# A change to a kernel

A Trainium2 kernel in Tile for eight cores. Each change is traced through the code before it is run; then its result is given, and at the end why.

## The inputs

From the reference program:

~~~python
kernel_name = 'mk_seq_preln_d1_jaxref_r8_f33dcc'
~~~

The reference program's inputs, by name, type and shape, before any split over the cores:

~~~text
L0_attn_X: bfloat16 [1, 2048, 256]
L0_attn_ln_g: bfloat16 [256]
L0_attn_ln_b: bfloat16 [256]
L0_attn_Wq: bfloat16 [256, 256]
L0_attn_bq: bfloat16 [256]
L0_attn_Wk: bfloat16 [256, 256]
L0_attn_bk: bfloat16 [256]
L0_attn_Wv: bfloat16 [256, 256]
L0_attn_bv: bfloat16 [256]
L0_attn_Wo: bfloat16 [256, 256]
L0_attn_bo: bfloat16 [256]
L0_ffn_SU_ug: bfloat16 [256]
L0_ffn_SU_dp: bfloat16 [1024]
L0_ffn_Wscale_ug: bfloat16 [2048]
L0_ffn_Wscale_dp: bfloat16 [256]
L0_ffn_W_up: bfloat16 [1024, 256]
L0_ffn_W_gate: bfloat16 [1024, 256]
L0_ffn_W_down: bfloat16 [256, 1024]
~~~

## The kernel

This version passes the check below.

~~~python
import itertools
import numpy as np
import ml_dtypes
import concourse.bass as bass
from concourse import mybir
dt = mybir.dt
AF = mybir.ActivationFunctionType
ALU = mybir.AluOpType
AX = mybir.AxisListType
BF, F32, I32 = dt.bfloat16, dt.float32, dt.int32
G = [list(range(8))]
NEG = -1.0e9
EPS = 1e-5
MARGIN = 280.0
KEYS = 64
LMAX = 1e30
def _had(n):
    h = np.array([[1.0]], np.float32)
    while h.shape[0] < n:
        h = np.block([[h, h], [h, -h]])
    return h
def _blk(a):
    return a.reshape(2, 128, 256).transpose(1, 0, 2).reshape(128, 512)
_CW = {}
NC0 = 128 * 3 + 2
def _consts():
    p = np.arange(128)
    tri = np.where(p[:, None] > p[None, :], NEG, 0.0)
    hm = np.zeros((128, 2), np.float32)
    for h in range(2):
        hm[32 * h:32 * h + 32, h] = 1.0
    half = np.concatenate([np.eye(128)[:, 64 * (r % 2):64 * (r % 2) + 64] for r in range(8)], 1)
    parts = [
        ("ident", np.eye(128)),
        ("tri", tri),
        ("maskq", np.concatenate([tri.T[:, 0:64]] * 2, 1)),
        ("hm", hm),
        ("H", _blk(_had(256) / 16.0)),
        ("Hp", _had(128)),
        ("Hn", -_had(128)),
        ("half", half),
    ]
    off = 0
    for n, a in parts:
        _CW[n] = (off, off + a.shape[1])
        off += a.shape[1]
    return np.concatenate([a for _, a in parts], 1).astype(np.float32).astype(ml_dtypes.bfloat16)
def input_shard_spec():
    ax = ("core_a", "core_b", "hbm")
    return {
        "L0_attn_Wq": (None, ax),
        "L0_attn_Wk": (None, ax),
        "L0_attn_Wv": (None, ax),
        "L0_attn_bq": (ax,),
        "L0_attn_bk": (ax,),
        "L0_attn_bv": (ax,),
        "L0_ffn_W_up": (ax, None),
        "L0_ffn_W_gate": (ax, None),
        "L0_ffn_W_down": (ax, None),
        "L0_ffn_Wscale_dp": (ax,),
    }
def kernel(tc, ins, outs):
    nc = tc.nc
    V, A, T, P, SY = nc.vector, nc.scalar, nc.tensor, nc.gpsimd, nc.sync
    I = {k.split("_", 1)[1]: v for k, v in ins.items()}
    out = outs[0]
    cdram = nc.inline_tensor(_consts(), name="consts")
    ncw = cdram.shape[1] - 512
    eng = mybir.EngineType
    with (
        tc.tile_pool(name="sb", bufs=1) as sb,
        tc.tile_pool(name="wk", bufs=2) as wk,
        tc.tile_pool(name="pp", bufs=4) as pp,
        tc.tile_pool(name="psS", bufs=2, space=bass.MemoryType.PSUM) as psS,
        tc.tile_pool(name="psA", bufs=1, space=bass.MemoryType.PSUM) as psA,
        tc.tile_pool(name="psM", bufs=3, space=bass.MemoryType.PSUM) as psM,
    ):
        def m(shape, d, name):
            return psM.tile(shape, d, name=name, tag="m")
        def cc(n, a=None, b=None):
            o, e = _CW[n]
            return cst[:, o + (a or 0): (e if b is None else o + b)]
        def gather(dst, src):
            with tc.collective(replica_groups=G, shared_outs=[dst], sems=1) as cl:
                (r,) = cl.sems
                inc = cl.remote_dma_broadcast_einops(dst, src, remote_sem=r, repeat="R p f -> S p R f")
                cl.wait_inc(r, inc, acquire=[dst])
        pid = SY.partition_id()
        xs = sb.tile([128, 2, 256], BF, name="xs")
        xr = I["attn_X"][0].rearrange("(c r j) d -> r c j d", c=4, r=8)
        for t in range(2):
            SY.dma_start(xs[:, t, :], xr[bass.ds(pid, 1), 2 * t:2 * t + 2].rearrange("r c j d -> (r c) j d"))
        cst = sb.tile([128, ncw], BF, name="cst")
        A.dma_start(cst[:, 0:NC0], cdram[:, 0:NC0])
        wqk = sb.tile([128, 2, 2, 128], BF, name="wqk")
        brow = sb.tile([1, 2, 128], BF, name="brow")
        V.memset(wqk[:], 0.0)
        V.memset(brow[:], 0.0)
        V.memset(brow[:, 1, 0:64].rearrange("o (g r) -> o g r", r=32)[:, :, 16:17], 1.0)
        for i, n in enumerate("qk"):
            for h in range(2):
                A.dma_start(wqk[:, i, :, 32 * h:32 * h + 16],
                            I[f"attn_W{n}"][:, 16 * h:16 * h + 16].rearrange("(k p) c -> p k c", p=128))
        gb = sb.tile([128, 2, 2], BF, name="gb")
        A.dma_start(gb[:, 0, :], I["attn_ln_g"].rearrange("(k p) -> p k", p=128))
        A.dma_start(gb[:, 1, :], I["attn_ln_b"].rearrange("(k p) -> p k", p=128))
        for i, n in enumerate("qk"):
            SY.dma_start(brow[:, i, 0:64].rearrange("o (h r) -> o h r", h=2)[:, :, 0:16],
                         I[f"attn_b{n}"].rearrange("(o h r) -> o h r", o=1, h=2))
        wv = sb.tile([128, 2, 32], BF, name="wv")
        SY.dma_start(wv[:], I["attn_Wv"].rearrange("(k p) c -> p k c", p=128))
        bv = sb.tile([1, 32], BF, name="bv")
        SY.dma_start(bv[:], I["attn_bv"].rearrange("(o c) -> o c", o=1))
        SY.dma_start(cst[:, NC0:ncw], cdram[:, NC0:ncw])
        hs = sb.tile([128, 64], BF, name="hs")
        wsu = sb.tile([128, 2, 1], BF, name="wsu")
        wn = sb.tile([128, 2, 256], BF, name="wn")
        wsd = sb.tile([32, 1], BF, name="wsd")
        wd = sb.tile([32, 1024], BF, name="wd")
        su = sb.tile([128, 2], BF, name="su")
        sd = sb.tile([128, 8], BF, name="sd")
        x4 = sb.tile([64, 4, 256], BF, name="x4")
        bob = sb.tile([64, 256], BF, name="bob")
        wo = sb.tile([128, 2, 256], BF, name="wo")
        SY.dma_start(wsu[:], I["ffn_Wscale_ug"].rearrange("(g r p) -> p g r", g=2, r=8)[:, :, bass.ds(pid, 1)])
        SY.dma_start(wn[:, 0, :], I["ffn_W_up"][:, :])
        SY.dma_start(wn[:, 1, :], I["ffn_W_gate"][:, :])
        SY.dma_start(su[:], I["ffn_SU_ug"].rearrange("(k p) -> p k", p=128))
        SY.dma_start(wd[:], I["ffn_W_down"][:, :])
        SY.dma_start(wsd[:], I["ffn_Wscale_dp"].rearrange("(p o) -> p o", o=1))
        SY.dma_start(sd[:], I["ffn_SU_dp"].rearrange("(k p) -> p k", p=128))
        SY.dma_start(bob[:], I["attn_bo"].rearrange("(o d) -> o d", o=1).to_broadcast([64, 256]))
        SY.dma_start(x4[:].unsqueeze(1), xr[bass.ds(pid, 1)].rearrange("r c j d -> j r c d"))
        SY.dma_start(hs[:].unsqueeze(1), cdram[:, ncw:ncw + 512].rearrange("p (r n) -> p r n", r=8)[:, bass.ds(pid, 1), :])
        SY.dma_start(wo[:], I["attn_Wo"].rearrange("(k p) d -> p k d", p=128))
        warm = sb.tile([128, 512], BF, name="warm")
        onesr = sb.tile([1, 128], BF, name="onesr")
        onec = sb.tile([128, 1], BF, name="onec")
        gbf = sb.tile([128, 2, 2], F32, name="gbf")
        bcol = sb.tile([128, 4], F32, name="bcol")
        hmf = sb.tile([128, 2], F32, name="hmf")
        bvb = sb.tile([128, 32], F32, name="bvb")
        nb = sb.tile([128, 2, 256], BF, name="nb")
        xnT = sb.tile([128, 2, 2, 2, 64], BF, name="xnT")
        xa = [sb.tile([128, 8, 2, 64], BF, name=f"xa{c}") for c in range(2)]
        xa23 = sb.tile([128, 8, 2, 2, 64], BF, name="xa23")
        mhalf = sb.tile([128, 1], F32, name="mhalf")
        qT = [sb.tile([128, 512], BF, name=f"qT{c}") for c in range(4)]
        kT = [sb.tile([128, 2, 512], BF, name=f"kT{c}") for c in range(4)]
        va = [sb.tile([128, 4, 2, 32], BF, name=f"va{c}") for c in range(4)]
        cm = [sb.tile([128, 4, 128], BF, name=f"cm{c}") for c in range(4)]
        kz = sb.tile([128, 2, KEYS], BF, name="kz")
        xb = sb.tile([64, 4, 256], F32, name="xb")
        flg = sb.tile([128, 4, 8], F32, name="flg")
        ans = [sb.tile([128, 8, 32], BF, name=f"an{c}") for c in range(4)]
        rcv = [sb.tile([128, 8, 32], BF, name=f"rcv{c}") for c in range(4)]
        flall = sb.tile([128, 8, 2], BF, name="flall")
        wall = sb.tile([128, 8, 768], BF, name="wall")
        oall = [sb.tile([64, 8, 256], BF, name=f"oall{c}") for c in range(4)]
        def tok(c, k):
            return xa[c][:, :, k, :] if c < 2 else xa23[:, :, c - 2, k, :]
        def clear(c):
            P.memset(va[c][:], 0.0)
            P.memset(va[c][:, :, :, 16:17], 1.0)
            P.memset(cm[c][:], 0.0)
        mvs = [sb.tile([128, 2], F32, name=f"mv{t}") for t in range(2)]
        rss = [sb.tile([128, 1], F32, name=f"rs{t}") for t in range(2)]
        def stats(t):
            st = wk.tile([128, 6], F32, name="st")
            V.bn_stats(st[:], xs[:, t, :])
            V.bn_aggr(mvs[t][:], st[:])
            ve = wk.tile([128, 1], F32, name="ve")
            V.tensor_scalar(ve[:], mvs[t][:, 1:2], 1.0 + EPS, EPS * EPS, ALU.mult, ALU.add)
            P.tensor_tensor(rss[t][:], ve[:], mhalf[:], ALU.pow)
        def own(t):
            V.tensor_scalar(nb[:, t, :], xs[:, t, :], mvs[t][:, 0:1], rss[t][:], ALU.subtract, ALU.mult)
            pt = m([128, 2, 2, 64], BF, "pt")
            for k in range(2):
                T.transpose(pt[:, k].rearrange("p c n -> p (c n)"), nb[:, t, 128 * k:128 * k + 128], cc("ident"))
            for k in range(2):
                V.tensor_scalar(xnT[:, t, :, k, :], pt[:, k], gbf[:, 0, k:k + 1], gbf[:, 1, k:k + 1], ALU.mult, ALU.add)
            if t == 0:
                with tc.collective(replica_groups=G, shared_outs=[xa[0][:], xa[1][:]], sems=2) as cl:
                    for c in range(2):
                        inc = cl.remote_dma_broadcast_einops(
                            xa[c][:].rearrange("p R k n -> p R (k n)"), xnT[:, 0, c].rearrange("p k n -> p (k n)"),
                            remote_sem=cl.sems[c], repeat="R p f -> S p R f")
                    for c in range(2):
                        cl.wait_inc(cl.sems[c], inc, acquire=[xa[c][:]])
            else:
                gather(xa23[:].rearrange("p R c k n -> p R (c k n)"), xnT[:, 1].rearrange("p c k n -> p (c k n)"))
        def biases():
            pb_ = m([128, 34], F32, "pbias")
            for i in range(2):
                T.matmul(pb_[:, i:i + 1], lhsT=brow[:, i, :], rhs=onesr[:, 0:1], start=True, stop=True)
            T.matmul(pb_[:, 2:34], lhsT=onesr[:], rhs=bv[:], start=True, stop=True)
            V.tensor_copy(bcol[:, 0:1], pb_[:, 0:1])
            V.tensor_copy(hmf[:], cc("hm"))
            V.tensor_scalar(bcol[:, 2:4], hmf[:], pb_[:, 1:2], None, ALU.mult)
            V.tensor_copy(bvb[:], pb_[:, 2:34])
        def proj_mm(c):
            pq = m([128, 512], F32, "pq")
            for k in range(2):
                T.matmul(pq[:], lhsT=wqk[:, 0, k, :], rhs=tok(c, k), start=k == 0, stop=k == 1)
            pk = m([128, 512], F32, "pk")
            for k in range(2):
                T.matmul(pk[:], lhsT=wqk[:, 1, k, :], rhs=tok(c, k), start=k == 0, stop=k == 1)
            return pq, pk
        def proj_evac(c, ps):
            pq, pk = ps
            V.tensor_scalar(qT[c][:], pq[:], bcol[:, 0:1], None, ALU.add)
            if c == 0:
                for h in range(2):
                    A.activation(kz[:, h], pk[:, 0:KEYS], AF.Identity, bias=bcol[:, 2 + h:3 + h], scale=hmf[:, h:h + 1])
            for h in range(2):
                if c == 0:
                    A.activation(kT[c][:, h], pk[:], AF.Identity, bias=bcol[:, 2 + h:3 + h], scale=hmf[:, h:h + 1])
                else:
                    V.tensor_scalar(kT[c][:, h], pk[:], hmf[:, h:h + 1], bcol[:, 2 + h:3 + h], ALU.mult, ALU.add)
        def proj_max(c):
            mx = wk.tile([128, 4, 2], F32, name="mx")
            pm = m([128, 4, 2, KEYS], F32, "pm")
            for j in range(4):
                first = c == 0 and j == 0
                T.matmul(pm[:, j], lhsT=qT[c][:, 128 * j:128 * j + 128], rhs=kz[:], start=True, stop=not first)
                if first:
                    T.matmul(pm[:, j].rearrange("p h n -> p (h n)"), lhsT=cc("ident"), rhs=cc("maskq"), start=False, stop=True)
            V.tensor_reduce(mx[:], pm[:], axis=AX.X, op=ALU.max)
            V.tensor_scalar(cm[c][:, :, 0:64].rearrange("p j (h r) -> p j h r", h=2)[:, :, :, 16], mx[:], -1.0, -MARGIN,
                            ALU.mult, ALU.add)
        def proj_shift(c):
            ps = m([128, 4, 128], F32, "ps")
            for j in range(4):
                T.matmul(ps[:, j, :], lhsT=cm[c][:, j, :], rhs=cc("ident"), start=True, stop=True)
            V.tensor_tensor(qT[c][:], ps[:].rearrange("p j n -> p (j n)"), qT[c][:], ALU.add)
        def project(c):
            ps = proj_mm(c)
            proj_evac(c, ps)
            yield
            yield
            proj_max(c)
            yield
            proj_shift(c)
            yield
            yield from values(c)
        def values(c):
            pv = m([128, 4, 32], F32, "pv")
            for j in range(4):
                for e in range(2):
                    po = pv[64 * e:64 * e + 64, j, :]
                    for k in range(2):
                        T.matmul(po, lhsT=tok(c, k)[:, 2 * j + e, :],
                                 rhs=wv[:, k, :], start=k == 0, stop=k == 1)
            V.tensor_tensor(va[c][:, :, :, 0:16], pv[:].rearrange("p j (h r) -> p j h r", h=2),
                            bvb[:].rearrange("p (h r) -> p h r", h=2).unsqueeze(1).to_broadcast([128, 4, 2, 16]), ALU.add)
            yield
        accs, Ss, prs = {}, {}, {}
        def span(c, kb):
            return max(0, 128 * (kb - 4 * c))
        def scores(c, kb):
            kc, kj, q0, diag = kb // 4, kb % 4, span(c, kb), kb >= 4 * c
            S = Ss[c, kb] = psS.tile([128, 2, 512], F32, name="S", tag="S")
            for h in range(2):
                T.matmul(S[:, h, q0:512], lhsT=kT[kc][:, h, 128 * kj:128 * kj + 128], rhs=qT[c][:, q0:512],
                         start=True, stop=not diag)
                if diag:
                    T.matmul(S[:, h, q0:q0 + 128], lhsT=cc("ident"), rhs=cc("tri"), start=False, stop=True)
        def exps(c, kb):
            q0 = span(c, kb)
            pr = prs[c, kb] = pp.tile([128, 2, 512], BF, name="pr")
            A.activation(pr[:, :, q0:512], Ss.pop((c, kb))[:, :, q0:512], AF.Exp, scale=0.25)
        def av(c, kb):
            kc, kj = kb // 4, kb % 4
            if kb == 0:
                accs[c] = psA.tile([128, 4, 2, 17], F32, name="acc", tag="acc")
                T.matmul(accs[c][:].rearrange("p j h r -> p (j h r)"), lhsT=warm[:, 0:128], rhs=warm[:, 0:136], start=True, stop=True)
            pr = prs.pop((c, kb))
            for j in range(max(0, kb - 4 * c), 4):
                for h in range(2):
                    T.matmul(accs[c][:, j, h, :], lhsT=pr[:, h, 128 * j:128 * j + 128], rhs=va[kc][:, kj, h, 0:17],
                             start=False, stop=True, skip_group_check=True)
            if kb == 4 * c + 3:
                rl = wk.tile([128, 4, 2], F32, name="rl")
                V.reciprocal(rl[:], accs[c][:, :, :, 16])
                for e in range(2):
                    V.tensor_tensor(ans[c][:].rearrange("p (j e) (h r) -> p j e h r", e=2, h=2)[:, :, e], accs[c][:, :, :, 0:16],
                                    rl[:].unsqueeze(3).to_broadcast([128, 4, 2, 16]), ALU.mult)
                V.tensor_scalar(flg[:, c].rearrange("p (s h) -> p s h", h=2), accs[c][:, :, :, 16], LMAX, None, ALU.is_le)
                send(c)
        def send(c):
            with tc.collective(replica_groups=G, shared_outs=[rcv[c][:]], sems=1) as cl:
                (r,) = cl.sems
                inc = cl.remote_dma_broadcast_einops(rcv[c][:], ans[c][:], remote_sem=r, rearrange="R p S f -> S p R f")
                cl.wait_inc(r, inc, acquire=[rcv[c][:]])
            if c == 3:
                fl = wk.tile([128, 2], BF, name="fl")
                V.tensor_reduce(fl[:, 0:1], flg[:].rearrange("p c s -> p (c s)"), axis=AX.X, op=ALU.min)
                V.tensor_copy(fl[:, 1:2], fl[:, 0:1])
                gather(flall[:], fl[:])
        def prep():
            wsuf = sb.tile([128, 2, 1], F32, name="wsuf")
            suf = sb.tile([128, 2], F32, name="suf")
            wdf = sb.tile([32, 1], F32, name="wdf")
            wsc = sb.tile([128, 2, 256], BF, name="wsc")
            wds = sb.tile([32, 1024], BF, name="wds")
            P.tensor_copy(wsuf[:], wsu[:])
            P.tensor_copy(suf[:], su[:])
            P.tensor_scalar(wdf[:], wsd[:], 1.0 / 64, 1.0, ALU.mult, ALU.mult)
            for g in range(2):
                P.tensor_scalar(wsc[:, g, :], wn[:, g, :], wsuf[:, g, :], 1.0, ALU.mult, ALU.mult)
            P.tensor_scalar(wds[:], wd[:], wdf[:], 1.0, ALU.mult, ALU.mult)
            P.tensor_tensor(xb[:], x4[:], bob[:].unsqueeze(1).to_broadcast([64, 4, 256]), ALU.add)
            mine = sb.tile([128, 768], BF, name="mine")
            yield
            pw = m([128, 2, 2, 128], BF, "pw")
            for k in range(2):
                for g in range(2):
                    T.transpose(pw[:, k, g, :], wsc[:, g, 128 * k:128 * k + 128], cc("ident"))
            wT = sb.tile([128, 2, 256], BF, name="wT")
            V.tensor_copy(wT[:], pw[:].rearrange("p k g n -> p k (g n)"))
            yield
            pd = m([128, 8, 32], BF, "pd")
            for j in range(8):
                T.transpose(pd[:, j, :], wds[:, 128 * j:128 * j + 128], cc("ident")[0:32, 0:32])
            wdt = sb.tile([128, 8, 32], BF, name="wdt")
            V.tensor_copy(wdt[:], pd[:])
            yield
            ph1 = m([128, 2, 256], F32, "ph1")
            for k in range(2):
                for j in range(2):
                    T.matmul(ph1[:, k, :], lhsT=cc("H", 256 * j + 128 * k, 256 * j + 128 * k + 128), rhs=wT[:, j, :],
                             start=j == 0, stop=j == 1)
            for k in range(2):
                V.tensor_scalar(mine[:, 256 * k:256 * k + 256], ph1[:, k, :], suf[:, k:k + 1], None, ALU.mult)
            yield
            ph = m([128, 8, 32], F32, "ph")
            h8 = _had(8)
            for i in range(8):
                for j in range(8):
                    T.matmul(ph[:, i, :], lhsT=cc("Hp" if h8[i, j] > 0 else "Hn"), rhs=wdt[:, j, :],
                             start=j == 0, stop=j == 7)
                if i % 2:
                    yield
            V.tensor_tensor(mine[:, 512:768].rearrange("p (i o) -> p i o", i=8), ph[:],
                            sd[:].unsqueeze(2).to_broadcast([128, 8, 32]), ALU.mult)
            gather(wall[:], mine[:])
        def tail(c):
            pa = m([128, 2, 64], F32, "pa")
            for k in range(2):
                T.matmul(pa[:, k, :], lhsT=rcv[c][:, 4 * k:4 * k + 4, :].rearrange("p r f -> p (r f)"), rhs=hs[:],
                         start=True, stop=True)
            aT = wk.tile([128, 2, 64], BF, name="aT")
            V.tensor_copy(aT[:], pa[:])
            yield
            px = m([64, 256], F32, "px")
            for k in range(2):
                T.matmul(px[:], lhsT=aT[:, k, :], rhs=wo[:, k, :], start=k == 0, stop=k == 1)
            x2 = wk.tile([64, 256], F32, name="x2")
            V.tensor_tensor(x2[:], px[:], xb[:, c, :], ALU.add)
            st = wk.tile([64, 6], F32, name="st2")
            V.bn_stats(st[:], x2[:])
            mv = wk.tile([64, 2], F32, name="mv2")
            V.bn_aggr(mv[:], st[:])
            ve = wk.tile([64, 1], F32, name="ve2")
            V.tensor_scalar(ve[:], mv[:, 1:2], EPS, None, ALU.add)
            rs = wk.tile([64, 1], F32, name="rs2")
            P.tensor_tensor(rs[:], ve[:], mhalf[0:64, :], ALU.pow)
            yield
            yield
            n = wk.tile([64, 256], BF, name="n")
            V.tensor_scalar(n[:], x2[:], mv[:, 0:1], rs[:], ALU.subtract, ALU.mult)
            yield
            pn = m([128, 2, 64], BF, "pn")
            for k in range(2):
                T.transpose(pn[:, k, :], n[:, 128 * k:128 * k + 128], cc("ident")[0:64, 0:64])
            u = wk.tile([128, 2, 64], BF, name="u")
            V.tensor_copy(u[:], pn[:])
            yield
            pg = m([128, 8, 64], F32, "pg")
            for i in range(8):
                for k in range(2):
                    T.matmul(pg[:, i, :], lhsT=wall[:, i, 256 * k + 128:256 * k + 256], rhs=u[:, k, :], start=k == 0, stop=k == 1)
            yield
            th = wk.tile([128, 8, 64], F32, name="th")
            A.activation(th[:], pg[:], AF.Tanh, scale=0.5)
            pup = m([128, 8, 64], F32, "pup")
            for i in range(8):
                for k in range(2):
                    T.matmul(pup[:, i, :], lhsT=wall[:, i, 256 * k:256 * k + 128], rhs=u[:, k, :], start=k == 0, stop=k == 1)
            z1 = wk.tile([128, 8, 64], F32, name="z1")
            V.scalar_tensor_tensor(z1[:], th[:], 1.0, pg[:], ALU.add, ALU.mult)
            yield
            z = wk.tile([128, 8, 64], BF, name="z")
            V.tensor_tensor(z[:], z1[:], pup[:], ALU.mult)
            yield
            po = m([64, 256], F32, "po")
            for i in range(8):
                T.matmul(po[:], lhsT=z[:, i, :], rhs=wall[:, :, 512 + 32 * i:544 + 32 * i], start=i == 0, stop=i == 7)
            os_ = wk.tile([64, 256], BF, name="os")
            V.tensor_tensor(os_[:], po[:], x2[:], ALU.add)
            gather(oall[c][:], os_[:])
            SY.dma_start(out[0, 512 * c:512 * c + 512].rearrange("(r j) d -> j r d", r=8), oall[c][:])
            yield
        def run(*gs):
            for _ in itertools.chain(*gs):
                pass
        def heat(n):
            if n:
                w = psA.tile([128, 512], F32, name="heat", tag="acc")
                for _ in range(n):
                    T.matmul(w[:], lhsT=warm[:, 0:128], rhs=warm[:], start=True, stop=True)
        with tc.manual_schedule(engines={eng.PE, eng.Activation, eng.DVE, eng.Pool}):
            V.memset(warm[:], 0.0)
            P.memset(mhalf[:], -0.5)
            P.memset(onesr[:], 1.0)
            P.memset(onec[:], 1.0)
            clear(0)
            heat(11)
            stats(0)
            stats(1)
            V.tensor_copy(gbf[:], gb[:])
            biases()
            own(0)
            own(1)
            clear(1)
            heat(3)
            a0 = proj_mm(0)
            proj_evac(0, a0)
            run(values(0))
            heat(3)
            proj_max(0)
            a1 = proj_mm(1)
            heat(2)
            proj_shift(0)
            proj_evac(1, a1)
            clear(2)
            clear(3)
            heat(2)
            steps = [(c, kb) for c in range(4) for kb in range(4 * c + 4)]
            fill = {n: [] for n in range(len(steps))}
            def put(g, *at):
                for n in at:
                    fill[n].append(g)
            def each(f, *a):
                f(*a)
                yield
            put(each(proj_max, 1), 0)
            put(each(proj_shift, 1), 1)
            put(values(1), 2)
            put(prep(), 2, 3, 4, 5, 6, 7, 8, 9, 10, 11)
            put(project(2), 5, 6, 7, 9, 10)
            put(tail(0), *range(11, 23))
            put(project(3), 16, 17, 18, 20, 21)
            put(tail(1), *range(21, 34))
            put(tail(2), *range(31, 40))
            scores(*steps[0])
            for n, (c, kb) in enumerate(steps):
                for g in fill[n]:
                    next(g, None)
                if n + 1 < len(steps):
                    scores(*steps[n + 1])
                exps(c, kb)
                if n:
                    av(*steps[n - 1])
            av(*steps[-1])
            run(*[g for n in fill for g in fill[n]], tail(3))
~~~

## The check

Each version is built for the chip and then run in the instruction-level simulator with its race detector on. The run must end, and the outputs must be finite and agree with the reference within bounds. A version can fail by a data race, a semaphore race, a deadlock, NaN or inf, wrong values, a read of memory that it has not written, or a refusal by the build. The simulator fills memory that was never written with NaN and refuses most reads of bytes that still belong to an earlier tile. Tile gives a tile its slot at its first write; tiles of one tag take their slots in the order in which the code first writes them, while other ready work may be reordered; a deadlock over slots is found when the kernel is built.

## Change 1, to the kernel above

~~~diff
--- before.py
+++ after.py
@@ -85,33 +85,27 @@
                 (r,) = cl.sems
                 inc = cl.remote_dma_broadcast_einops(dst, src, remote_sem=r, repeat="R p f -> S p R f")
                 cl.wait_inc(r, inc, acquire=[dst])
-        pid = SY.partition_id()
         xs = sb.tile([128, 2, 256], BF, name="xs")
         xr = I["attn_X"][0].rearrange("(c r j) d -> r c j d", c=4, r=8)
-        for t in range(2):
-            SY.dma_start(xs[:, t, :], xr[bass.ds(pid, 1), 2 * t:2 * t + 2].rearrange("r c j d -> (r c) j d"))
         cst = sb.tile([128, ncw], BF, name="cst")
-        A.dma_start(cst[:, 0:NC0], cdram[:, 0:NC0])
+        gb = sb.tile([128, 2, 2], BF, name="gb")
+        wraw = sb.tile([128, 3, 2, 32], BF, name="wraw")
+        braw = sb.tile([1, 3, 32], BF, name="braw")
+        with tc.manual_schedule(engines={eng.SP, eng.Activation}):
+            pid = SY.partition_id()
+            for t in range(2):
+                SY.dma_start(xs[:, t, :], xr[bass.ds(pid, 1), 2 * t:2 * t + 2].rearrange("r c j d -> (r c) j d"))
+            A.dma_start(cst[:, 0:NC0], cdram[:, 0:NC0])
+            A.dma_start(gb[:, 0, :], I["attn_ln_g"].rearrange("(k p) -> p k", p=128))
+            A.dma_start(gb[:, 1, :], I["attn_ln_b"].rearrange("(k p) -> p k", p=128))
+            for i, n in ((1, "k"), (0, "q")):
+                A.dma_start(wraw[:, i], I[f"attn_W{n}"].rearrange("(k p) c -> p k c", p=128))
+            for i, n in ((1, "k"), (0, "q"), (2, "v")):
+                SY.dma_start(braw[:, i, :], I[f"attn_b{n}"].rearrange("(o c) -> o c", o=1))
+            SY.dma_start(wraw[:, 2], I["attn_Wv"].rearrange("(k p) c -> p k c", p=128))
+        SY.dma_start(cst[:, NC0:ncw], cdram[:, NC0:ncw])
         wqk = sb.tile([128, 2, 2, 128], BF, name="wqk")
         brow = sb.tile([1, 2, 128], BF, name="brow")
-        V.memset(wqk[:], 0.0)
-        V.memset(brow[:], 0.0)
-        V.memset(brow[:, 1, 0:64].rearrange("o (g r) -> o g r", r=32)[:, :, 16:17], 1.0)
-        for i, n in enumerate("qk"):
-            for h in range(2):
-                A.dma_start(wqk[:, i, :, 32 * h:32 * h + 16],
-                            I[f"attn_W{n}"][:, 16 * h:16 * h + 16].rearrange("(k p) c -> p k c", p=128))
-        gb = sb.tile([128, 2, 2], BF, name="gb")
-        A.dma_start(gb[:, 0, :], I["attn_ln_g"].rearrange("(k p) -> p k", p=128))
-        A.dma_start(gb[:, 1, :], I["attn_ln_b"].rearrange("(k p) -> p k", p=128))
-        for i, n in enumerate("qk"):
-            SY.dma_start(brow[:, i, 0:64].rearrange("o (h r) -> o h r", h=2)[:, :, 0:16],
-                         I[f"attn_b{n}"].rearrange("(o h r) -> o h r", o=1, h=2))
-        wv = sb.tile([128, 2, 32], BF, name="wv")
-        SY.dma_start(wv[:], I["attn_Wv"].rearrange("(k p) c -> p k c", p=128))
-        bv = sb.tile([1, 32], BF, name="bv")
-        SY.dma_start(bv[:], I["attn_bv"].rearrange("(o c) -> o c", o=1))
-        SY.dma_start(cst[:, NC0:ncw], cdram[:, NC0:ncw])
         hs = sb.tile([128, 64], BF, name="hs")
         wsu = sb.tile([128, 2, 1], BF, name="wsu")
         wn = sb.tile([128, 2, 256], BF, name="wn")
@@ -193,22 +187,16 @@
             pb_ = m([128, 34], F32, "pbias")
             for i in range(2):
                 T.matmul(pb_[:, i:i + 1], lhsT=brow[:, i, :], rhs=onesr[:, 0:1], start=True, stop=True)
-            T.matmul(pb_[:, 2:34], lhsT=onesr[:], rhs=bv[:], start=True, stop=True)
+            T.matmul(pb_[:, 2:34], lhsT=onesr[:], rhs=braw[:, 2, :], start=True, stop=True)
             V.tensor_copy(bcol[:, 0:1], pb_[:, 0:1])
-            V.tensor_copy(hmf[:], cc("hm"))
             V.tensor_scalar(bcol[:, 2:4], hmf[:], pb_[:, 1:2], None, ALU.mult)
             V.tensor_copy(bvb[:], pb_[:, 2:34])
-        def proj_mm(c):
-            pq = m([128, 512], F32, "pq")
-            for k in range(2):
-                T.matmul(pq[:], lhsT=wqk[:, 0, k, :], rhs=tok(c, k), start=k == 0, stop=k == 1)
+        def proj_k(c):
             pk = m([128, 512], F32, "pk")
             for k in range(2):
                 T.matmul(pk[:], lhsT=wqk[:, 1, k, :], rhs=tok(c, k), start=k == 0, stop=k == 1)
-            return pq, pk
-        def proj_evac(c, ps):
-            pq, pk = ps
-            V.tensor_scalar(qT[c][:], pq[:], bcol[:, 0:1], None, ALU.add)
+            return pk
+        def evac_k(c, pk):
             if c == 0:
                 for h in range(2):
                     A.activation(kz[:, h], pk[:, 0:KEYS], AF.Identity, bias=bcol[:, 2 + h:3 + h], scale=hmf[:, h:h + 1])
@@ -217,6 +205,13 @@
                     A.activation(kT[c][:, h], pk[:], AF.Identity, bias=bcol[:, 2 + h:3 + h], scale=hmf[:, h:h + 1])
                 else:
                     V.tensor_scalar(kT[c][:, h], pk[:], hmf[:, h:h + 1], bcol[:, 2 + h:3 + h], ALU.mult, ALU.add)
+        def proj_q(c):
+            pq = m([128, 512], F32, "pq")
+            for k in range(2):
+                T.matmul(pq[:], lhsT=wqk[:, 0, k, :], rhs=tok(c, k), start=k == 0, stop=k == 1)
+            return pq
+        def evac_q(c, pq):
+            V.tensor_scalar(qT[c][:], pq[:], bcol[:, 0:1], None, ALU.add)
         def proj_max(c):
             mx = wk.tile([128, 4, 2], F32, name="mx")
             pm = m([128, 4, 2, KEYS], F32, "pm")
@@ -234,9 +229,9 @@
                 T.matmul(ps[:, j, :], lhsT=cm[c][:, j, :], rhs=cc("ident"), start=True, stop=True)
             V.tensor_tensor(qT[c][:], ps[:].rearrange("p j n -> p (j n)"), qT[c][:], ALU.add)
         def project(c):
-            ps = proj_mm(c)
-            proj_evac(c, ps)
-            yield
+            evac_q(c, proj_q(c))
+            yield
+            evac_k(c, proj_k(c))
             yield
             proj_max(c)
             yield
@@ -250,7 +245,7 @@
                     po = pv[64 * e:64 * e + 64, j, :]
                     for k in range(2):
                         T.matmul(po, lhsT=tok(c, k)[:, 2 * j + e, :],
-                                 rhs=wv[:, k, :], start=k == 0, stop=k == 1)
+                                 rhs=wraw[:, 2, k, :], start=k == 0, stop=k == 1)
             V.tensor_tensor(va[c][:, :, :, 0:16], pv[:].rearrange("p j (h r) -> p j h r", h=2),
                             bvb[:].rearrange("p (h r) -> p h r", h=2).unsqueeze(1).to_broadcast([128, 4, 2, 16]), ALU.add)
             yield
@@ -305,7 +300,7 @@
             wds = sb.tile([32, 1024], BF, name="wds")
             P.tensor_copy(wsuf[:], wsu[:])
             P.tensor_copy(suf[:], su[:])
-            P.tensor_scalar(wdf[:], wsd[:], 1.0 / 64, 1.0, ALU.mult, ALU.mult)
+            P.tensor_scalar(wdf[:], wsd[:], 1.0 / 32, 1.0, ALU.mult, ALU.mult)
             for g in range(2):
                 P.tensor_scalar(wsc[:, g, :], wn[:, g, :], wsuf[:, g, :], 1.0, ALU.mult, ALU.mult)
             P.tensor_scalar(wds[:], wd[:], wdf[:], 1.0, ALU.mult, ALU.mult)
@@ -344,7 +339,18 @@
             V.tensor_tensor(mine[:, 512:768].rearrange("p (i o) -> p i o", i=8), ph[:],
                             sd[:].unsqueeze(2).to_broadcast([128, 8, 32]), ALU.mult)
             gather(wall[:], mine[:])
+        def gate_up(dst, c0, lo, hi, u):
+            for i in range(lo, hi):
+                for k in range(2):
+                    T.matmul(dst[:, i - lo, :], lhsT=wall[:, i, 256 * k + c0:256 * k + c0 + 128], rhs=u[:, k, :],
+                             start=k == 0, stop=k == 1)
+        def down(po, zs, lo, hi):
+            for i in range(lo, hi):
+                T.matmul(po[:], lhsT=zs[:, i - lo, :], rhs=wall[:, :, 512 + 32 * i:544 + 32 * i], start=i == 0, stop=i == 7)
         def tail(c):
+            last = c == 3
+            hot = heat if last else (lambda n: None)
+            hot(6)
             pa = m([128, 2, 64], F32, "pa")
             for k in range(2):
                 T.matmul(pa[:, k, :], lhsT=rcv[c][:, 4 * k:4 * k + 4, :].rearrange("p r f -> p (r f)"), rhs=hs[:],
@@ -352,6 +358,7 @@
             aT = wk.tile([128, 2, 64], BF, name="aT")
             V.tensor_copy(aT[:], pa[:])
             yield
+            hot(1)
             px = m([64, 256], F32, "px")
             for k in range(2):
                 T.matmul(px[:], lhsT=aT[:, k, :], rhs=wo[:, k, :], start=k == 0, stop=k == 1)
@@ -361,41 +368,62 @@
             V.bn_stats(st[:], x2[:])
             mv = wk.tile([64, 2], F32, name="mv2")
             V.bn_aggr(mv[:], st[:])
-            ve = wk.tile([64, 1], F32, name="ve2")
-            V.tensor_scalar(ve[:], mv[:, 1:2], EPS, None, ALU.add)
             rs = wk.tile([64, 1], F32, name="rs2")
-            P.tensor_tensor(rs[:], ve[:], mhalf[0:64, :], ALU.pow)
+            P.tensor_scalar(rs[:], mv[:, 1:2], EPS, -0.5, ALU.add, ALU.pow)
+            yield
             yield
             yield
             n = wk.tile([64, 256], BF, name="n")
             V.tensor_scalar(n[:], x2[:], mv[:, 0:1], rs[:], ALU.subtract, ALU.mult)
             yield
+            hot(6)
             pn = m([128, 2, 64], BF, "pn")
             for k in range(2):
                 T.transpose(pn[:, k, :], n[:, 128 * k:128 * k + 128], cc("ident")[0:64, 0:64])
             u = wk.tile([128, 2, 64], BF, name="u")
             V.tensor_copy(u[:], pn[:])
             yield
-            pg = m([128, 8, 64], F32, "pg")
-            for i in range(8):
-                for k in range(2):
-                    T.matmul(pg[:, i, :], lhsT=wall[:, i, 256 * k + 128:256 * k + 256], rhs=u[:, k, :], start=k == 0, stop=k == 1)
-            yield
-            th = wk.tile([128, 8, 64], F32, name="th")
-            A.activation(th[:], pg[:], AF.Tanh, scale=0.5)
-            pup = m([128, 8, 64], F32, "pup")
-            for i in range(8):
-                for k in range(2):
-                    T.matmul(pup[:, i, :], lhsT=wall[:, i, 256 * k:256 * k + 128], rhs=u[:, k, :], start=k == 0, stop=k == 1)
-            z1 = wk.tile([128, 8, 64], F32, name="z1")
-            V.scalar_tensor_tensor(z1[:], th[:], 1.0, pg[:], ALU.add, ALU.mult)
-            yield
-            z = wk.tile([128, 8, 64], BF, name="z")
-            V.tensor_tensor(z[:], z1[:], pup[:], ALU.mult)
-            yield
-            po = m([64, 256], F32, "po")
-            for i in range(8):
-                T.matmul(po[:], lhsT=z[:, i, :], rhs=wall[:, :, 512 + 32 * i:544 + 32 * i], start=i == 0, stop=i == 7)
+            po = None
+            if last:
+                hot(1)
+                pg2 = psS.tile([128, 2, 512], F32, name="pg2", tag="S")
+                pu2 = psS.tile([128, 2, 512], F32, name="pu2", tag="S")
+                pgs = [pg2[:, f, 0:256].rearrange("p (i n) -> p i n", i=4) for f in range(2)]
+                pus = [pu2[:, f, 0:256].rearrange("p (i n) -> p i n", i=4) for f in range(2)]
+                sil = wk.tile([128, 2, 4, 64], BF, name="sil")
+                z = wk.tile([128, 2, 4, 64], BF, name="zl")
+                for f in range(2):
+                    gate_up(pgs[f], 128, 4 * f, 4 * f + 4, u)
+                    A.activation(sil[:, f], pgs[f], AF.Silu)
+                for f in range(2):
+                    gate_up(pus[f], 0, 4 * f, 4 * f + 4, u)
+                po = m([64, 256], F32, "po")
+                hot(2)
+                for f in range(2):
+                    V.tensor_tensor(z[:, f], sil[:, f], pus[f], ALU.mult)
+                    down(po, z[:, f], 4 * f, 4 * f + 4)
+            else:
+                pg = m([128, 8, 64], F32, "pg")
+                gate_up(pg[:, 0:4], 128, 0, 4, u)
+                yield
+                gate_up(pg[:, 4:8], 128, 4, 8, u)
+                yield
+                th = wk.tile([128, 8, 64], F32, name="th")
+                A.activation(th[:], pg[:], AF.Tanh, scale=0.5)
+                pup = m([128, 8, 64], F32, "pup")
+                gate_up(pup[:, 0:4], 0, 0, 4, u)
+                yield
+                z1 = wk.tile([128, 8, 64], F32, name="z1")
+                V.scalar_tensor_tensor(z1[:], th[:], 1.0, pg[:], ALU.add, ALU.mult)
+                gate_up(pup[:, 4:8], 0, 4, 8, u)
+                yield
+                z = wk.tile([128, 8, 64], BF, name="z")
+                V.scalar_tensor_tensor(z[:], z1[:], 0.5, pup[:], ALU.mult, ALU.mult)
+                yield
+                po = m([64, 256], F32, "po")
+                down(po, z[:, 0:4], 0, 4)
+                yield
+                down(po, z[:, 4:8], 4, 8)
             os_ = wk.tile([64, 256], BF, name="os")
             V.tensor_tensor(os_[:], po[:], x2[:], ALU.add)
             gather(oall[c][:], os_[:])
@@ -405,12 +433,14 @@
             for _ in itertools.chain(*gs):
                 pass
         def heat(n):
-            if n:
-                w = psA.tile([128, 512], F32, name="heat", tag="acc")
-                for _ in range(n):
-                    T.matmul(w[:], lhsT=warm[:, 0:128], rhs=warm[:], start=True, stop=True)
+            w = m([128, 512], F32, "heat")
+            for _ in range(n):
+                T.matmul(w[:], lhsT=warm[:, 0:128], rhs=warm[:], start=True, stop=True)
         with tc.manual_schedule(engines={eng.PE, eng.Activation, eng.DVE, eng.Pool}):
             V.memset(warm[:], 0.0)
+            V.memset(wqk[:], 0.0)
+            V.memset(brow[:], 0.0)
+            V.memset(brow[:, 1, 0:64].rearrange("o (g r) -> o g r", r=32)[:, :, 16:17], 1.0)
             P.memset(mhalf[:], -0.5)
             P.memset(onesr[:], 1.0)
             P.memset(onec[:], 1.0)
@@ -418,24 +448,32 @@
             heat(11)
             stats(0)
             stats(1)
+            for i in (1, 0):
+                A.copy(wqk[:, i, :, 0:64].rearrange("p k (h r) -> p k h r", h=2)[:, :, :, 0:16],
+                       wraw[:, i].rearrange("p k (h r) -> p k h r", h=2))
             V.tensor_copy(gbf[:], gb[:])
+            own(0)
+            V.tensor_copy(hmf[:], cc("hm"))
+            own(1)
+            for i in (1, 0):
+                V.tensor_copy(brow[:, i, 0:64].rearrange("o (h r) -> o h r", h=2)[:, :, 0:16],
+                              braw[:, i, :].rearrange("o (h r) -> o h r", h=2))
+            heat(2)
             biases()
-            own(0)
-            own(1)
             clear(1)
-            heat(3)
-            a0 = proj_mm(0)
-            proj_evac(0, a0)
+            heat(2)
+            k0 = proj_k(0)
+            evac_k(0, k0)
+            evac_q(0, proj_q(0))
             run(values(0))
-            heat(3)
+            heat(1)
             proj_max(0)
-            a1 = proj_mm(1)
             heat(2)
             proj_shift(0)
-            proj_evac(1, a1)
+            q1 = proj_q(1)
+            evac_q(1, q1)
             clear(2)
             clear(3)
-            heat(2)
             steps = [(c, kb) for c in range(4) for kb in range(4 * c + 4)]
             fill = {n: [] for n in range(len(steps))}
             def put(g, *at):
@@ -444,23 +482,29 @@
             def each(f, *a):
                 f(*a)
                 yield
+            put(each(lambda: evac_k(1, proj_k(1))), 0)
             put(each(proj_max, 1), 0)
             put(each(proj_shift, 1), 1)
             put(values(1), 2)
             put(prep(), 2, 3, 4, 5, 6, 7, 8, 9, 10, 11)
-            put(project(2), 5, 6, 7, 9, 10)
-            put(tail(0), *range(11, 23))
-            put(project(3), 16, 17, 18, 20, 21)
-            put(tail(1), *range(21, 34))
-            put(tail(2), *range(31, 40))
+            put(project(2), 4, 5, 6, 8, 9)
+            put(tail(0), *range(10, 24))
+            put(project(3), 14, 15, 17, 19, 21)
+            put(tail(1), *range(17, 32))
+            put(tail(2), *range(28, 40))
             scores(*steps[0])
+            late = []
             for n, (c, kb) in enumerate(steps):
-                for g in fill[n]:
-                    next(g, None)
                 if n + 1 < len(steps):
                     scores(*steps[n + 1])
                 exps(c, kb)
                 if n:
-                    av(*steps[n - 1])
+                    late.append(steps[n - 1])
+                    if late[-1][1]:
+                        for q in late:
+                            av(*q)
+                        late = []
+                for g in fill[n]:
+                    next(g, None)
             av(*steps[-1])
             run(*[g for n in fill for g in fill[n]], tail(3))
~~~

### Trace

1. The hunks, in the diff's order.
 - Input loads: `wraw` [128,3,2,32], `braw` [1,3,32] and `gb` are declared early. The first loads sit in a `manual_schedule` of SP and Activation, and `wv`, `bv` and the strided loads into `wqk`/`brow` go.
 - `biases`: reads `braw[:, 2, :]`, and the `hmf` copy leaves it.
 - `proj_mm`/`proj_evac` become `proj_k`, `evac_k`, `proj_q`, `evac_q`; `project` follows.
 - `values`: `wraw[:, 2, k, :]` replaces `wv`.
 - `prep`: 1/64 becomes 1/32.
 - `gate_up` and `down` are new. `tail` gains a `last` branch (tag S of psS, Silu), more yields and a fused pow on Pool.
 - `heat` moves from psA "acc" to psM "m".
 - Prologue: memsets, copies and `own`/`biases` reordered.
 - Main loop: `fill` after `exps`/`av`, a `late` list, new put positions.

2. Are the bytes of `wqk` all written? `V.memset(wqk[:], 0.0)` opens the DVE order. Then `A.copy(wqk[:, i, :, 0:64]...[:, :, :, 0:16], wraw[:, i]...)` has shape [128,2,2,16] on both sides (32 columns split h=2, r=16). Head h lands at column 32h, as the old loads put it. Indices 1=k and 0=q agree with the loads. The WAW of DVE and ACT is a tracked dependency. Closed.

3. `brow`: the memset to 1.0 hits column 16 of each 32 in row i=1; the later copies write 0:16 only, so it survives. `braw[:, 2, :]` is [1,32], loaded from `attn_bv` by the loop entry `(2, "v")`. `wraw[:, 2]` is loaded from `attn_Wv`. Both exist before their first reads.

4. `hmf`: `V.tensor_copy(hmf[:], cc("hm"))` stands after `own(0)` and before `biases()`, whose `V.tensor_scalar(bcol[:, 2:4], hmf[:], ...)` is its first reader. The hm columns are 384:386, inside NC0 = 386, loaded on the ACT queue. `gbf` is copied before `own(0)`, and `mhalf` is set before `stats`. Closed.

5. `pid` is produced on SP in the new block before the xs loads, and later SP DMAs use the same value. `xs`, `cst` and `gb` keep their destinations. How two manual blocks sharing Activation are joined is not printed; they are sequential, not nested, and no printed line makes an ACT DMA wait on later compute.

6. Arithmetic of the FFN. Old: z = (tanh(g/2)+1)·g·up with 1/64. Silu(g) = 0.5·g·(1+tanh(g/2)), so the missing 0.5 was in 1/64. Now `wdf` uses 1/32; the ordinary branch has `V.scalar_tensor_tensor(z[:], z1[:], 0.5, pup[:], ...)` and the last branch has Silu itself. Both agree with the old product.

7. `P.tensor_scalar(rs[:], mv[:, 1:2], EPS, -0.5, ALU.add, ALU.pow)`: (var+EPS)^-0.5, as before, with operands in SBUF. GpSimd sees no PSUM. Pow already ran on Pool through `tensor_tensor`. Closed.

8. PSUM banks: S is 4 KiB × 2 = 4 banks, acc 1, m 3, total 8. `heat` [128,512] F32 is 2 KiB and fits an m slot. It is never read, so it frees after its own matmuls.

9. Can tag m deadlock? Tiles held across yields matter. Segments of an ordinary `tail`: 1 pa, 2 px and rs, 3 and 4 empty, 5 n, 6 pn, 7 pg half, 8 pg half, 9 th and pup half, 10 z1 (ends pg) and pup half, 11 z (ends pup), 12 po half, 13 po rest and gather.
 With `tail(0)` at 10..23, segment t runs at n = 9+t; `tail(1)` at 16+t; `tail(2)` at 27+t. `prep` starts at 2: ph is first written at n=6 and last read at n=10.
 - n=6: ph held, `project(2)` pm: 2 live. n=8 ps and n=9 pv: 2 live each.
 - n=10: `prep` ends ph first, then `tail(0)` writes pa.
 - n=17: pg held, `project(3)` pm, then `tail(1)` pa: 2 at a time.
 - n=18: pg and pup held, `tail(1)` px: 3 live, exactly the limit; px ends with its x2 add.
 - n=19: z1 ends pg, then ps beside pup: 2.
 - n=21: po and pv: 2. n=25, 26: pg and pup of `tail(1)` alone. n=28: po and pa. n=36: pg and pup. n=39: po of `tail(2)`.
 Never above 3.

10. Would strict rotation over slots change this? From ph, the later tiles are pm, ps, pv; under rotation pv would want ph's slot at n=9 while ph's reader sits at n=10 behind pv's evacuation on DVE, a cycle. Tile allocates from a free pool, so pv takes the slot that pm or ps released. The suspicion closes on that rule.

11. `late`: steps 0, 4, 12, 24 have kb=0. At n=1 step 0 is stored; at n=2 steps 0 and 1 run in order. `prs` then holds steps 0, 1, 2: three of pp's four buffers. At n=6, steps 4, 5, 6: three. At n=39 step 38 (kb=14) flushes, then `av(*steps[-1])`. No step is lost. acc: `accs[1]` is first written at n=6, and the last readers of `accs[0]` are emitted at n=4.

12. S: `scores(n+1)` precedes `exps(n)`, so S[n] and S[n+1] use the two slots, and S[n-1] was read by `exps(n-1)`. Sound.

13. Producers before users. `qT[1]`: `evac_q` in the prologue, max at fill 0, shift at fill 1; first scores at n=3. `kT[1]`: fill 0, first used by step 8. `va[1]`: fill 2, first used by step 8. `project(2)` ends at 9; scores of step 12 come at n=11. `project(3)` ends at 21; scores of step 24 at n=23. `rcv[1]` is sent at n=12 and read at 17; `rcv[2]` sent at 24, read at 28; `wall` gathered at 10, read at 16; `xb` written at fill 2.

14. wk has two buffers. x2: `tail(0)` 11..22, `tail(1)` 18..29, `tail(2)` from 29, reusing the slot ended at 22. mv2 and rs2 end at segment 5; u spans segments 6 to 10. No third overlaps. `tail(3)` starts after `run` has finished `tail(2)`.

15. The last branch. `pg2` and `pu2` are the two S slots, and all exps are behind them. Halves f=0,1 lie at `[:, f, 0:256]`, each in its own 2 KiB bank, so ACT reads one bank while PE writes the other; only written columns are read. The Trainium skill's PSUM page says `first_mm` clears bits, not data, in one bank × quadrant: each i-group finishes before the next starts, and po accumulates in a bank of its own through both `down` calls (start i==0, stop i==7). The split of po across yields in other tails is safe likewise. `V.tensor_tensor(z[:, f], sil[:, f], pus[f], ...)` has one PSUM input. Closed.

16. Silu is in the ScalarE function list. The Trainium skill's ScalarE page warns that a function absent from the active set yields garbage, but also that a load is placed before each activation needing one; the switch costs time only.

17. `heat` is defined after `tail` in the same scope, and `tail(3)` first runs later, so the name resolves. The n=18 and n=9 tag-m moments are the tightest; 3 slots and the free pool close them. Remaining doubts are the two manual blocks and Silu in the build. The forecast is a pass; the riskiest new access is px at n=18, closed by `tile_pool(name="psM", bufs=3, ...)`.

Verdict before the run: it passes the check (chance of passing: 85 in 100).

### Result

The version was refused by the build.

~~~text
AssertionError: tensor_scalar on nc.gpsimd: op0=add and op1=pow must each be one of bypass, add, subtract, mult, max, min, is_equal, is_gt, is_ge, is_le, is_lt, the Pool engine's TENSOR_SCALAR op set (neuron-cc: NCC_IXCG966 "Instruction engine check failed (Pool)"; a bit-vector op pair is a Vector-engine-only form there, NCC_IBIR766). not_equal and the bit-vector ops run on nc.vector.tensor_scalar; divide, pow, mod and abs_max on neither engine's tensor_scalar
~~~

## Trying a fix

The message says that `tensor_scalar` on `nc.gpsimd` was given op0=add and op1=pow, and that `pow` is outside the Pool engine's set for it. `P` is `nc.gpsimd`, and the one such call is the line that change 1 put into `tail`: `P.tensor_scalar(rs[:], mv[:, 1:2], EPS, -0.5, ALU.add, ALU.pow)`. `P.tensor_tensor` with `ALU.pow` in `stats` is another form and was accepted in the passing kernel. A repair that keeps the power on Pool has to supply (variance + EPS)^-0.5 with the add and the power split. `V.tensor_scalar` is no home for `pow` either, by the same message. The add stays on Pool as `mult` by 1.0, then `add` of EPS, both in the set, and spares DVE an instruction. The other Pool `tensor_scalar` calls, all in `prep`, use only `mult`.

~~~diff
--- before.py
+++ after.py
@@ -370,5 +370,7 @@
             V.bn_aggr(mv[:], st[:])
             rs = wk.tile([64, 1], F32, name="rs2")
-            P.tensor_scalar(rs[:], mv[:, 1:2], EPS, -0.5, ALU.add, ALU.pow)
+            ve = wk.tile([64, 1], F32, name="ve2")
+            P.tensor_scalar(ve[:], mv[:, 1:2], 1.0, EPS, ALU.mult, ALU.add)
+            P.tensor_tensor(rs[:], ve[:], mhalf[0:64, :], ALU.pow)
             yield
             yield
~~~

Both Pool forms are now legal: `mult` and `add` are in the printed set, and the `tensor_tensor` power is the line that passed before. Multiplying by 1.0 leaves the variance unchanged. `ve2` is a small tile, written and read within one segment, so its two buffers suffice. The remaining risk is a fault that the refusal hid: the SP and Activation manual block, Silu in the last tail, or the slots of tag m. Steps 9 to 16 leave that risk moderate. Chance of passing: 82 in 100.

The patched version passed the check.

The run confirms that the build accepts the split pair and that the values stay within bounds; it was not run on a chip. The patch cures the fault. It keeps the add on Pool, so Vector is still spared that instruction, but gives up the fusion: Pool runs two instructions, and `ve2` needs a tile again. The add could also go back to `V.tensor_scalar`, as before the change.

## Why change 1 failed

The rule that decides the case comes from the build's message: an op must be allowed in the instruction form that uses it, on the engine that runs it. Before the change the sum was a Vector instruction, `V.tensor_scalar(ve[:], mv[:, 1:2], EPS, None, ALU.add)`, and the power a separate one against `mhalf`, which holds -0.5. That split kept every op in a form that the build accepts.

On a chip. The build refuses this version, so no program exists and nothing reaches a chip.

The trace in hindsight. Step 7 reached the deciding line and closed it wrongly: "Pow already ran on Pool through `tensor_tensor`. Closed." It assumed that an ALU op accepted in one instruction form on an engine is accepted in another form there. It checked the arithmetic, that the operands lie in SBUF and that Pool touches no PSUM, but not the combination of engine, instruction and op.

The printed code gave a warning: both powers had gone through a tile filled with -0.5 for that purpose, after the add had been done on `V`.

Step 17 then placed the remaining doubt on the two manual blocks and Silu, and named px at n=18 as the riskiest access. The refusal came from none of these, and the patched version passed with all of them in place. Step 2 slips in saying that `V.memset(wqk[:], 0.0)` opens the DVE order, since `V.memset(warm[:], 0.0)` stands before it; its conclusion does not depend on that.

To carry over. When a change moves an op to another instruction form or another engine, as in fusing two elementwise instructions into one `tensor_scalar`, check each op against the set which that form allows on that engine. An op that works in `tensor_tensor` on Pool, here `pow`, may be refused in `tensor_scalar`.
